# A change to a kernel

A Trainium2 kernel in raw Bass. Each change is traced through the code before it is run; then its result is given, and at the end why.

## The inputs

From the reference program:

~~~python
kernel_name = 'mk_decoder_preln_d2_seqx_r8_1ef056'
~~~

The reference program's inputs, by name, type and shape:

~~~text
x: float32 [4, 256, 128]
ctx_1024: float32 [4, 256, 128]
mask_BxS2_bk0: bool [4, 256]
L0_attn_in_proj_w: float32 [128, 772]
L0_attn_conv_w: float32 [512, 1, 4]
L0_attn_conv_b: float32 [512]
L0_attn_dt_bias: float32 [4]
L0_attn_A_log: float32 [4]
L0_attn_D: float32 [4]
L0_attn_norm_w: float32 [256]
L0_attn_out_proj_w: float32 [256, 128]
L0_xattn_ln_x_w: float32 [128]
L0_xattn_ln_x_b: float32 [128]
L0_xattn_ln_l_w: float32 [128]
L0_xattn_ln_l_b: float32 [128]
L0_xattn_Wq: float32 [128, 512]
L0_xattn_Wkv: float32 [128, 1024]
L0_xattn_q_scale: float32 [64]
L0_xattn_k_scale: float32 [64]
L0_xattn_Wo: float32 [512, 128]
L0_xattn_ln_o_w: float32 [128]
L0_xattn_ln_o_b: float32 [128]
L0_ffn_wf: float32 [128, 128]
L0_ffn_uf: float32 [128, 128]
L0_ffn_bf: float32 [128]
L0_ffn_wi: float32 [128, 128]
L0_ffn_ui: float32 [128, 128]
L0_ffn_bi: float32 [128]
L0_ffn_wc: float32 [128, 128]
L0_ffn_uc: float32 [128, 128]
L0_ffn_bc: float32 [128]
L0_ffn_wo: float32 [128, 128]
L0_ffn_uo: float32 [128, 128]
L0_ffn_bo: float32 [128]
L0_ffn_in_c: float32 [128]
L1_attn_qw: float16 [128, 128]
L1_attn_kw: float16 [128, 128]
L1_attn_vw: float16 [128, 128]
L1_attn_ow: float16 [128, 128]
L1_xattn_wq: float32 [128, 128]
L1_xattn_wk: float32 [128, 128]
L1_xattn_wv: float32 [128, 128]
L1_xattn_wo: float32 [128, 128]
L1_ffn_gate_w: float32 [16, 128]
L1_ffn_ws_in: float32 [128, 128]
L1_ffn_vs_in: float32 [128, 128]
L1_ffn_ws_out: float32 [128, 128]
L1_ffn_e_win: float32 [16, 128, 64]
L1_ffn_e_vin: float32 [16, 128, 64]
L1_ffn_e_wout: float32 [16, 64, 128]
~~~

## The kernel

This version passes the check below. Parts that the changes do not touch are left out, as marked.

~~~python
from contextlib import ExitStack
import concourse.bass as bass
from concourse import mybir
F32 = mybir.dt.float32
F16 = mybir.dt.float16
BF16 = mybir.dt.bfloat16
U8 = mybir.dt.uint8
U32 = mybir.dt.uint32
I32 = mybir.dt.int32
ALU = mybir.AluOpType
ACT = mybir.ActivationFunctionType
AX = mybir.AxisListType
P = 128
B = 4
S = 256
D = 128
NT = B * S // P
EPS = 1e-5
MH = 4
MC = 4
TAPS = 4
XH = 8
XD = 64
XC = 4
AH = 16
AD = 8
TOPC = 5
E = 16
TOPE = 4
HC = 9
PADE = E + 4
SPEC_M = [("in_w", 772), ("conv_w", 16), ("conv_b", 4), ("dt_bias", 4), ("a_log", 4), ("skip", 2), ("norm_w", 2), ("out_w", 256)]
SPEC_X = [("lnx_w", 1), ("lnx_b", 1), ("lnl_w", 1), ("lnl_b", 1), ("q_scale", 1), ("k_scale", 1), ("wq", 512), ("wkv", 1024), ("wo", 512),
          ("lno_w", 128), ("lno_b", 128), ("q_scale_row", 64), ("k_scale_row", 64)]
SPEC_F = [("wf", 128), ("uf", 128), ("wi", 128), ("ui", 128), ("wc", 128), ("uc", 128), ("wo", 128), ("uo", 128),
          ("bf", 1), ("bi", 1), ("bc", 1), ("bo", 1), ("in_c", 1)]
SPEC_A = [("qw", 128), ("kw", 128), ("vw", 128), ("ow", 128)]
SPEC_C = [("wq", 128), ("wk", 128), ("wv", 128), ("wo", 128)]
SPEC_E = [("gate", 16), ("ws_in", 128), ("vs_in", 128), ("e_win", 1024), ("e_vin", 1024), ("w_out", 1152)]
SPEC_K = [("ident", 128), ("ones", 128), ("tri", 128), ("gmask", 384), ("dft", 768), ("idft", 512), ("keep", 1), ("sixteen", 1),
          ("jmod", 8), ("bd", 128), ("permute", 128)]
SPEC_R = [("cos", 256), ("sin", 256)]
SPEC_H = [("ident", 128), ("selq1", 512), ("selq2", 512), ("selk1", 512), ("selk2", 512)]
SPEC_B = [("ident", 128), ("mask_row", 128), ("mask_col", 128), ("expand", 1024)]
def width(spec):
    return sum(n for _, n in spec)
def columns(tile, spec):
    at, out = 0, {}
    for name, n in spec:
        out[name] = tile[:, at:at + n]
        at += n
    return out
class Uses:
    def __init__(self, first):
        self.first = first
        self.number = {}
    def add(self, key):
        assert key not in self.number, key
        self.number[key] = len(self.number)
        return self.number[key]
def decoder(nc, io, stages=6):
    ctx = ExitStack()
    with ctx:
        def sb(name, shape, dt=F32):
            return ctx.enter_context(nc.sbuf_tensor(name, shape, dt))[:]
        def sem(name):
            return ctx.enter_context(nc.semaphore(name))
        ps = ctx.enter_context(nc.psum_tensor("ps", [P, 8 * 512], F32))
        for_act, for_vec = Uses(0), Uses(4)
        def pbank(uses, key, n=512):
            b = uses.first + uses.number[key] % 4
            return ps[:, b * 512:b * 512 + n]
# ... lines 73 to 83 left out
        stats = sb("stats", [P, 7, NT, 6])
        mv = sb("mv", [P, 7, NT, 2])
        rstd = sb("rstd", [P, 7, NT])
        rtmp = sb("rtmp", [P, 7, NT])
        half = sb("half", [P, 64])
        XTOP = 13664
        WA = 24128
        WB = 12800
        regA, regB = sb("regA", [P, WA]), sb("regB", [P, WB])
        class Carve:
            def __init__(self, region, size, at=0):
                self.region, self.size, self.at = region, size, at
            def f32(self, n):
                a = self.region[:, self.at:self.at + n]
                self.at += n
                assert self.at <= self.size, (self.at, self.size)
                return a
            def f16(self, n):
                return self.f32(n // 2).bitcast(F16)
            def bf16(self, n):
                return self.f32(n // 2).bitcast(BF16)
        a = Carve(regA, WA, XTOP)
        xc = a.f32(MC * 1024).rearrange("p (c t) -> p c t", c=MC)
        zs = a.f32(2 * 1024).rearrange("p (c t) -> p c t", c=2)
# ... lines 108 to 122 left out
        ow2 = a.f32(256).rearrange("p (c n) -> p c n", c=2)
        a = Carve(regA, XTOP)
        pT = a.f32(3 * 1024).rearrange("p (v k q) -> p v k q", v=3, k=4)
        q1 = a.f16(XH * 512).rearrange("p (h t) -> p h t", h=XH)
# ... lines 127 to 135 left out
        ort = a.f32(2 * NT).rearrange("p (v t) -> p v t", v=2)
        bb = Carve(regB, WB)
        kc = bb.f16(XH * 1024).rearrange("p (h t) -> p h t", h=XH)
        vac = bb.f32(NT * XC * 192).rearrange("p (t c n) -> p t c n", t=NT, c=XC)
# ... lines 140 to 145 left out
        shift = sb("shift", [P, 2])
        a = Carve(regA, WA, XTOP)
        w_a, w_c, w_r = a.f16(width(SPEC_A)), a.f32(width(SPEC_C)), a.f32(width(SPEC_R))
        w_h, w_b = a.f16(width(SPEC_H)), a.bf16(width(SPEC_B))
        A1, C1, R, KH, KB = columns(w_a, SPEC_A), columns(w_c, SPEC_C), columns(w_r, SPEC_R), columns(w_h, SPEC_H), columns(w_b, SPEC_B)
        above = a.at
        uh = a.f32(4 * 128).rearrange("p (g n) -> p g n", g=4)
        halfb = a.f32(2)
# ... lines 154 to 157 left out
        hT = cx.rearrange("p t n -> p (t n)").rearrange("p (t n) -> p t n", t=B)
        a = Carve(regA, XTOP)
        wa32 = a.f32(512)
        wrot = a.f32(256)
# ... lines 162 to 170 left out
        rec1 = a.f32(B * 32).rearrange("p (b q h) -> p b q h", b=B, q=2)
        a = Carve(regA, WA, above)
        oT1 = a.f32(2 * 256).rearrange("p (v n) -> p v n", v=2)
        pT1 = a.f32(3 * 1536).rearrange("p (v n) -> p v n", v=3)
        prod = w_m[:, 0:1024].rearrange("p (f n) -> p f n", f=2)
        qr = cx.rearrange("p t n -> p (t n)").rearrange("p (h b n) -> p h b n", h=2, b=B)
        sab = cnT.rearrange("p b s -> p (b s)").rearrange("p (f n) -> p f n", f=2)
        mbd = w_f[:, 0:512].rearrange("p (b h j) -> p b h j", b=B, h=16)
        a = Carve(w_x, width(SPEC_X))
        place = a.f32(B * 512).rearrange("p (b t h r) -> p b t h r", b=B, t=2, h=2)
        hit = a.f32(B * 5 * 8).rearrange("p (b k j) -> p b k j", b=B, k=5)
        hitw = a.f32(B * 5 * 8).rearrange("p (b k j) -> p b k j", b=B, k=5)
        trec = a.f32(B)
        tsum = a.f32(B)
        a = Carve(w_f, width(SPEC_F), 512)
        top, tope, delta, delf, roll = [a.f32(B * 8).rearrange("p (b n) -> p b n", b=B) for _ in range(5)]
        topi, delm = [a.f32(B * 8).rearrange("p (b n) -> p b n", b=B).bitcast(U32) for _ in range(2)]
        a = Carve(regA, XTOP)
        hid = a.f32(HC * 1024).rearrange("p (c t) -> p c t", c=HC)
        sil = a.f32(2 * 512).rearrange("p (v n) -> p v n", v=2)
        hmul = a.f32(2 * 512).rearrange("p (v n) -> p v n", v=2)
        gex = a.f32(NT * E).rearrange("p (t e) -> p t e", t=NT)
        gde = a.f32(NT * E).rearrange("p (t e) -> p t e", t=NT)
        gpad = a.f32(NT * PADE).rearrange("p (t e) -> p t e", t=NT)
        grep = a.f32(NT * PADE).rearrange("p (t e) -> p t e", t=NT)
        gtop = a.f32(NT * 8).rearrange("p (t e) -> p t e", t=NT)
        gfind = a.f32(NT * 8).rearrange("p (t e) -> p t e", t=NT)
        gsum = a.f32(NT)
        grec = a.f32(NT)
        comb = a.f32(NT * E).rearrange("p (t e) -> p t e", t=NT)
        comr = a.f32(2 * NT * E).rearrange("p (v t e) -> p v t e", v=2, t=NT)
        comb3 = a.bf16(NT * 48).rearrange("p (t s e) -> p t s e", t=NT, s=3)
        combT = a.bf16(1024)
        bb = Carve(regB, WB)
        w_e = bb.f32(width(SPEC_E))
        G = columns(w_e, SPEC_E)
        va1 = bb.f32(NT * AH * 32).rearrange("p (t h n) -> p t h n", t=NT, h=AH)
        kr = bb.f32(2 * 512).rearrange("p (h b n) -> p h b n", h=2, b=B)
        vr = bb.f32(2 * 512).rearrange("p (h b n) -> p h b n", h=2, b=B)
        vo = bb.f32(1024).rearrange("p (b n) -> p b n", b=B)
        pr = bb.f32(3 * 512).rearrange("p (f n) -> p f n", f=3)
        names = ["x_in", "m_in", "k_in", "c_in", "xw_in", "f_in", "a_in", "h_in", "r_in", "b_in", "c1_in", "e_in", "mask_in", "stored"]
        x_in, m_in, k_in, c_in, xw_in, f_in, a_in, h_in, r_in, b_in, c1_in, e_in, mask_in, stored = [sem(n) for n in names]
        act_full, act_free, vec_full, vec_free = sem("act_full"), sem("act_free"), sem("vec_full"), sem("vec_free")
        ln_var, ln_rstd, ln_rows, x_ready = sem("ln_var"), sem("ln_rstd"), sem("ln_rows"), sem("x_ready")
        half_set = sem("half_set")
        pool_step = sem("pool_step")
        vec_step = sem("vec_step")
        act_step = sem("act_step")
        block = ctx.enter_context(nc.Block())
        LN = {"mamba": 0, "ctx": 1, "lat": 2, "rec": 3, "attn": 4, "corr": 5, "moe": 6}
        ROW = {0: 0, 1: 1, 2: 0, 3: 1, 4: 0, 5: 1, 6: 0}
        ORDER = []
        for n, (p, c) in enumerate([(p, c) for p in range(2) for c in (2, 3, 4, 5, 0, 1)]):
            ORDER.append(("in", p, c))
            if n == 5:
                ORDER.append(("cum", 0, 0))
            ORDER.append(("context", n, 0) if n < B else ("value", 0, n - B))
        def each(step, s, b):
            return [(step, s, 2 * b), (step, s, 2 * b + 1)]
        ORDER += [("front", 0, 0)] + each("head", 0, 0) + [("decay", 0, 0)] + each("norm", 0, 0) + [("front", 1, 0)] + each("parts", 0, 0)
        ORDER += [("back", 0, 0)] + each("turn", 0, 0) + each("head", 0, 1) + [("decay", 1, 0)] + each("norm", 0, 1) + [("out", 0, 0)]
        ORDER += each("parts", 0, 1) + [("front", 2, 0)] + each("turn", 0, 1) + [("back", 1, 0), ("rows2", 0, 0), ("latent", 0, 0)]
        ORDER += each("head", 1, 0) + [("decay", 2, 0)] + each("norm", 1, 0) + [("out", 1, 0)] + each("parts", 1, 0) + [("front", 3, 0)]
        ORDER += each("turn", 1, 0) + [("back", 2, 0)] + each("head", 2, 0) + [("decay", 3, 0)] + each("norm", 2, 0)
        ORDER += [("out", 2, 0)] + each("parts", 2, 0) + [("rows2", 1, 0)] + each("value", 1, 0) + each("turn", 2, 0)
        BESIDE = {0: [("back", 3, 0)], 1: [("out", 3, 0)], 6: [("rows2", 2, 0)], 8: [("rows2", 3, 0), ("halves", 0, 0)]}
        for n in range(B * XH + 9):
            b, h = n // XH, n % XH
            k = b + 1
            if n < B * XH:
                ORDER.append(("sim", b, h))
            ORDER += BESIDE.get(n, [])
            if 1 <= b < 3:
                ORDER += {0: each("norm", 0, k), 1: each("parts", 0, k), 2: each("turn", 0, k)}.get(h, [])
            if k < B:
                ORDER += {0: [("latent", k, 0)], 2: each("norm", 1, k), 3: each("parts", 1, k), 4: each("turn", 1, k) + each("head", 2, k),
                          5: each("norm", 2, k), 6: each("parts", 2, k), 7: each("turn", 2, k) + each("value", 1, k)}.get(h, [])
            if 0 <= n - 2 < B * XH:
                ORDER.append(("pv", (n - 2) // XH, (n - 2) % XH))
            if k < B and h == 1:
                ORDER += each("head", 1, k)
            if b >= 1:
                ORDER += {3: [("result", b - 1, 0)], 4: [("rows3", b - 1, 0)]}.get(h, [])
                ORDER += {5: [("turn3", b - 1, 0)], 6: [("gates", b - 1, 0)], 7: [("cell", b - 1, 0)]}.get(h if b == B else h - 2, [])
            if 2 <= b <= B and h < 2:
                ORDER += [("gates", b - 2, 0)] if h == 0 else [("cell", b - 2, 0)]
            if b < 2 and h == 7:
                ORDER += each("head", 0, k + 1)
            if b == B:
                ORDER += {3: [("corr_rows", "k", i) for i in range(B)], 4: [("corr_rows", "v", i) for i in range(B)],
                          5: [("corr_vo", 0, 0)], 6: [("corr_spectra", 0, 0)]}.get(h, [])
        UNIT = {}
        for step, s, tile in ORDER:
            if step == "head":
                UNIT[s, tile] = len(UNIT)
        AORDER = [("row", 0, i) for i in range(4)] + [("stack", 0, 0)]
        for n in range(4 * B + 4):
            b, i = n // 4, n % 4
            if b + 1 < B:
                AORDER.append(("row", b + 1, i))
            if b < B:
                AORDER.append(("col", b, i))
            if 0 <= n - 1 < 4 * B:
                AORDER.append(("pv", (n - 1) // 4, (n - 1) % 4))
            if 0 <= n - 2 < 4 * B:
                AORDER.append(("back", (n - 2) // 4, (n - 2) % 4))
            if b + 1 < B and i == 3:
                AORDER.append(("stack", b + 1, 0))
            if n >= 4 and i == 2:
                AORDER.append(("turn", b - 1, 0))
            if n >= 4 and i == 3:
                AORDER.append(("out", b - 1, 0))
            if n >= 12:
                AORDER.append((("rows5", "turn5", "queries", "spectra", "delays", "weights", "mix", "out5")[n - 12], 0, 0))
        EORDER = [(step, p, 0) for step, p in (
            ("rows6", 0), ("rows5", 1), ("turn6", 0), ("turn5", 1), ("logits", 0), ("queries", 1))]
        EORDER += [("up", 0, 8), ("spectra", 1, 0), ("choice", 0, 0), ("delays", 1, 0), ("up", 0, 0), ("weights", 1, 0), ("up", 0, 1)]
        EORDER += [("mix", 1, 0), ("up", 0, 2), ("out5", 1, 0), ("up", 0, 3), ("rows6", 1, 0), ("up", 0, 4), ("turn6", 1, 0), ("logits", 1, 0)]
        EORDER += [("up", 0, 5), ("choice", 1, 0), ("up", 0, 6), ("up", 0, 7)] + [("up", 1, c) for c in (8, 0, 1)] + [("down", 0, 0), ("down", 0, 1)]
        EORDER += [("up", 1, c) for c in range(2, 8)] + [("down", 1, 2), ("down", 1, 3)]
        LORDER = AORDER + EORDER
        da_ready, conv_ready, w_ready, gated, ysq_ready = sem("da_ready"), sem("conv_ready"), sem("w_ready"), sem("gated"), sem("ysq_ready")
        tap_ready, lead_parts, parts_ready, q_scaled, ident16_set = sem("tap_ready"), sem("lead_parts"), sem("parts_ready"), sem("q_scaled"), sem("ident16_set")
        dt_abs, dt_log, ea_ready = sem("dt_abs"), sem("dt_log"), sem("ea_ready")
        den_ready, decay_ready, msq_ready, rms_ready = sem("den_ready"), sem("decay_ready"), sem("msq_ready"), sem("rms_ready")
        sq_ready, ssq_ready, rnk_ready = sem("sq_ready"), sem("ssq_ready"), sem("rnk_ready")
        val_ones, vac_mask, shift_ready = sem("val_ones"), sem("vac_mask"), sem("shift_ready")
        ovar_ready, orstd_ready = sem("ovar_ready"), sem("orstd_ready")
        cell_ready, gates_ready, halves_ready = sem("cell_ready"), sem("gates_ready"), sem("halves_ready")
        rope_ready, lead_ready, wa_ready, mneg_zero, mneg_ready, va1_ones = sem("rope_ready"), sem("lead_ready"), sem("wa_ready"), sem("mneg_zero"), sem("mneg_ready"), sem("va1_ones")
        place_zero, prod_ready, mbd_ready, corr_diff, corr_exp = sem("place_zero"), sem("prod_ready"), sem("mbd_ready"), sem("corr_diff"), sem("corr_exp")
        gpad_set, comb_ready = sem("gpad_set"), sem("comb_ready")
        res_ready, rest_ready = sem("res_ready"), sem("rest_ready")
        @block.tensor
        def _(pe):
            def act_bank(key):
                n = for_act.add(key)
                if n >= 4:
                    pe.wait_ge(act_free, n - 3)
                return pbank(for_act, key)
            def vec_bank(key):
                n = for_vec.add(key)
                if n >= 4:
                    pe.wait_ge(vec_free, n - 3)
                return pbank(for_vec, key)
            def act_has(key):
                pe.wait_ge(act_free, for_act.number[key] + 1)
            def vec_has(key):
                pe.wait_ge(vec_free, for_vec.number[key] + 1)
            def rows_turn(k, b):
                pe.wait_ge(ln_rows, 4 * k + b + 1)
                t = act_bank(("uT", k, b))
                for hf in range(2):
                    last = pe.transpose(t[:, hf * P:(hf + 1) * P], urow[ROW[k]][:, 2 * b + hf, :], ident)
                last.then_inc(act_full, 1)
            def values(s, tile):
                if s == 0:
                    act_has(("uT", 1, tile // 2))
                else:
                    vec_has(("uT", 2, tile // 2))
                t = act_bank(("xv", s, tile))
                pe.matmul(t, (cnT, uT[0])[s][:, tile // 2, tile % 2 * P:(tile % 2 + 1) * P], X0["wkv"][:, 512:1024],
                          start=True, stop=True).then_inc(act_full, 1)
            def head_rows(s, tile):
                u = UNIT[s, tile]
                if s == 0:
                    act_has(("uT", 1, tile // 2))
                else:
                    vec_has(("uT", 2, tile // 2))
                t = vec_bank(("kr", u))
                w = X0["wq"] if s == 2 else X0["wkv"][:, 0:512]
                pe.matmul(t, (uT[0] if s else cnT)[:, tile // 2, tile % 2 * P:(tile % 2 + 1) * P], w, start=True, stop=True).then_inc(vec_full, 1)
            def head_turn(s, tile):
                u = UNIT[s, tile]
                pe.wait_ge(parts_ready, u + 1)
                t = act_bank(("kT", u)).bitcast(F16)
                for h in range(XH):
                    last = pe.transpose(t[:, h * P:(h + 1) * P], parts[:, u % 2, h * P:(h + 1) * P], ident16)
                last.then_inc(act_full, 1)
                if s == 2:
                    t = act_bank(("qT", u)).bitcast(F16)
                    for c in range(XC):
                        last = pe.transpose(t[:, c * P:(c + 1) * P], parts[:, u % 2, 1024 + c * P:1024 + (c + 1) * P], ident16)
                    last.then_inc(act_full, 1)
            def corr_rows(name, b):
                t = act_bank(("cr", name, b))
                for hf in range(2):
                    src = (uT[1] if name == "q" else cT)[:, b, hf * P:(hf + 1) * P]
                    last = pe.matmul(t[:, hf * P:(hf + 1) * P], src, C1["w" + name], start=True, stop=True)
                last.then_inc(act_full, 1)
            def spectrum(f):
                t = act_bank(("fk", f))
                for hf in range(2):
                    at = hf * 384 + f * P
                    last = pe.matmul(t, K["dft"][:, at:at + P], kr[:, hf, :, :], start=(hf == 0), stop=(hf == 1))
                last.then_inc(act_full, 1)
# ... lines 368 to 377 left out
            for kind, b, c in ORDER:
                h = c
                if kind == "in":
                    t = vec_bank(("in", b, c)) if c >= 2 else act_bank(("in", b, c))
                    pe.matmul(t, M["in_w"][:, c * P:(c + 1) * P], uT[0][:, 2 * b:2 * b + 2, :], start=True, stop=True)\
                      .then_inc(vec_full if c >= 2 else act_full, 1)
                elif kind == "cum":
                    pe.wait_ge(da_ready, 1)
# ... lines 386 to 396 left out
                elif kind == "value":
                    if b == 0 and c == 0:
                        pe.wait_ge(xw_in, 16)
                    values(b, c)
# ... lines 401 to 446 left out
                elif kind == "latent":
                    pe.wait_ge(ln_rows, 4 * 2 + b + 1)
                    t = vec_bank(("uT", 2, b))
                    for hf in range(2):
# ... lines 451 to 502 left out
                elif kind == "turn3":
                    pe.wait_ge(ln_rows, 4 * 3 + b + 1)
                    t = vec_bank(("uT", 3, b))
                    for hf in range(2):
# ... lines 507 to 553 left out
            for p in range(2):
                for k in range(2):
                    pe.wait_ge(lead_ready, 2 * p + k + 1)
                    pe.wait_ge(rest_ready, 2 * p + k + 1)
                    for j in range(4):
                        t = act_bank(("st", p, k, j)) if k == 0 else vec_bank(("st", p, k, j))
                        for s in range(2):
                            sel = KH[("selq1", "selq2", "selk1", "selk2")[2 * k + s]][:, j * P:(j + 1) * P]
                            last = pe.matmul(t, sel, qh[:, k, s, p * 512:(p + 1) * 512], start=(s == 0), stop=(s == 1))
                        last.then_inc(vec_full if k else act_full, 1)
            for kind, b, i in LORDER:
                p, c, pair = b, i, (2 * b, 2 * b + 1)
# ... lines 566 to 717 left out
        def _(act):
            steps = 0
            def after(ins):
                nonlocal steps
                steps += 1
                ins.then_inc(act_step, 1)
                act.wait_ge(act_step, steps)
            def full(key):
                act.wait_ge(act_full, for_act.number[key] + 1)
            def vec_bank_full(key):
                act.wait_ge(vec_full, for_vec.number[key] + 1)
            def vec_bank_read(key):
                act.wait_ge(vec_free, for_vec.number[key] + 1)
            def copy_out(key, dst, src, scale=1.0):
                full(key)
                act.activation(dst, src, ACT.Copy, scale=scale).then_inc(act_free, 1)
            def copy_uT(k, b):
                copy_out(("uT", k, b), uT[ROW[k]][:, b, :], pbank(for_act, ("uT", k, b), S))
            def values(s, tile):
                key = ("xv", s, tile)
                full(key)
                dst = (val[:, tile % 4, :, :] if s else vac[:, tile, :, :]).rearrange("p c (s d) -> p c s d", s=3)[:, :, 0::2, :]
                act.activation(dst, pbank(for_act, key).rearrange("p (c s d) -> p c s d", c=XC, s=2), ACT.Copy,
                               scale=maskf[:, tile:tile + 1] if s == 0 else 1.0).then_inc(act_free, 1)
            def head_square(s, tile):
                u = UNIT[s, tile]
                vec_bank_full(("kr", u))
                if u >= 2:
                    act.wait_ge(parts_ready, u - 1)
                act.activation(sqr[:, u % 2, :], pbank(for_vec, ("kr", u)), ACT.Square).then_inc(sq_ready, 1)
            def head_lead(s, tile):
# ... lines 749 to 753 left out
                if u >= 2:
                    act.wait_ge(act_full, for_act.number[("qT", u - 2)] + 1 if ("qT", u - 2) in for_act.number else for_act.number[("kT", u - 2)] + 1)
                if s == 2:
                    rows = sqr[:, u % 2, :].rearrange("p (h d) -> p h d", h=XH).unsqueeze(2).broadcast_to([P, XH, 2, XD])
# ... lines 758 to 762 left out
            def head_turned(s, tile):
                u = UNIT[s, tile]
                at = (tile % 4 if s else tile) * P
                copy_out(("kT", u), (kc, kl, q1)[s][:, :, at:at + P], pbank(for_act, ("kT", u)).bitcast(F16).rearrange("p (h t) -> p h t", h=XH))
                if s == 2:
                    copy_out(("qT", u), q2[:, :, at:at + P], pbank(for_act, ("qT", u), 256).bitcast(F16).rearrange("p (c t) -> p c t", c=XC))
            def corr_rows(name, b):
                copy_out(("cr", name, b), {"q": qr, "k": kr, "v": vr}[name][:, :, b, :],
                         pbank(for_act, ("cr", name, b), 256).rearrange("p (h n) -> p h n", h=2))
# ... lines 772 to 779 left out
            def conv_silu():
                p, c = waiting.pop(0)
                vec_bank_read(("in", p, c))
                o = xc[:, c - 2, p * 512:(p + 1) * 512]
                act.activation(o, o, ACT.Silu).then_inc(conv_ready, 1)
            for kind, b, c in ORDER:
                h = c
                if kind == "in" and c >= 2:
                    key, k = ("in", b, c), c - 2
                    vec_bank_full(key)
                    act.activation(xc[:, k, b * 512:(b + 1) * 512], pbank(for_vec, key), ACT.Identity, bias=M["conv_b"][:, k:k + 1],
                                   scale=M["conv_w"][:, 4 * k + 3:4 * k + 4]).then_inc(tap_ready, 1)
                    waiting.append((b, c))
                    if len(waiting) > 2:
                        conv_silu()
# ... lines 795 to 857 left out
            if stages < 3:
                return
            for p in range(2):
                full(("h", p))
                act.activation(hT[:, 2 * p:2 * p + 2, :], pbank(for_act, ("h", p)).rearrange("p (t n) -> p t n", t=2), ACT.Tanh,
                               bias=F["bo"]).then_inc(act_free, 1)
            if stages < 4:
                return
            for p in range(2):
                for b in (2 * p, 2 * p + 1):
# ... lines 868 to 877 left out
            for kind, b, i in LORDER:
# ... lines 879 to 894 left out
                elif kind == "turn":
                    if b >= 2:
                        vec_bank_full(("out4", b - 2))
                    copy_out(("oT1", b), oT1[:, b % 2, :], pbank(for_act, ("oT1", b), 256))
                elif kind in ("turn5", "turn6"):
                    for b in pair:
                        copy_uT(int(kind[-1]), b)
                elif kind == "queries":
                    for b in pair:
                        corr_rows("q", b)
                elif kind == "weights":
                    act.wait_ge(corr_diff, p + 1)
                    act.activation(tope[:, 2 * p:2 * p + 2, 0:TOPC], delta[:, 2 * p:2 * p + 2, 0:TOPC], ACT.Exp).then_inc(corr_exp, 1)
                elif kind == "mix":
                    full(("mix", p))
                    if p == 0:
                        act.wait_ge(place_zero, 1)
                    mix = pbank(for_act, ("mix", p), 256).rearrange("p (b t g) -> p b t g", b=2, t=2)
                    for hf in range(2):
                        last = act.activation(place[:, 2 * p:2 * p + 2, :, hf, hf::2], mix, ACT.Copy)
                    last.then_inc(act_free, 1)
                elif kind == "logits":
                    full(("gl", p))
                    act.activation(gex[:, 4 * p:4 * p + 4, :], pbank(for_act, ("gl", p), 4 * E).rearrange("p (t e) -> p t e", t=4), ACT.Exp,
                                   scale=-1.0).then_inc(act_free, 1)
                elif kind == "up":
                    key = ("hin", p, c)
                    full(key)
                    if len(used) >= 2:
                        vec_bank_read(used[-2])
                    act.activation(sil[:, len(used) % 2, :], pbank(for_act, key), ACT.Silu).then_inc(act_free, 1)
                    used.append(("cw" if c < 8 else "vin", p, c))
        @block.vector
        def _(vec):
            steps = 0
            def after(ins):
                nonlocal steps
                steps += 1
                ins.then_inc(vec_step, 1)
                vec.wait_ge(vec_step, steps)
            def full(key):
                vec.wait_ge(vec_full, for_vec.number[key] + 1)
            def own(key):
                vec.wait_ge(vec_free, for_vec.number[key] + 1)
            def act_read(key):
                vec.wait_ge(act_free, for_act.number[key] + 1)
            def var(k, b, src):
                vec.bn_stats(stats[:, k, 2 * b, :], src[:, 2 * b, :])
                after(vec.bn_stats(stats[:, k, 2 * b + 1, :], src[:, 2 * b + 1, :]))
                vec.bn_aggr(mv[:, k, 2 * b, :], stats[:, k, 2 * b, :])
                vec.bn_aggr(mv[:, k, 2 * b + 1, :], stats[:, k, 2 * b + 1, :]).then_inc(ln_var, 1)
            def rows(k, b, src):
                vec.wait_ge(ln_rstd, 4 * k + b + 1)
                for t in (2 * b, 2 * b + 1):
                    last = vec.tensor_scalar(urow[ROW[k]][:, t, :], src[:, t, :], mv[:, k, t, 0:1], rstd[:, k, t:t + 1],
                                             ALU.subtract, ALU.mult)
                last.then_inc(ln_rows, 1)
            def residual(key, b):
                full(key)
                xb = x[:, 2 * b:2 * b + 2, :]
                vec.tensor_tensor(xb, xb, pbank(for_vec, key, 256).rearrange("p (t n) -> p t n", t=2), ALU.add).then_inc(vec_free, 1)
                own(key)
            vec.wait_ge(x_in, 16)
            for b in range(B):
                var(0, b, x)
            vec.wait_ge(c_in, 16)
            for b in range(B):
                rows(0, b, x)
            for b in range(B):
                var(1, b, cx)
            vec.wait_ge(m_in, 16)
            full("dt")
            vec.tensor_tensor(dtx, pbank(for_vec, "dt", 32).rearrange("p (t h) -> p t h", h=MH),
                              M["dt_bias"].unsqueeze(1).broadcast_to([P, NT, MH]), ALU.add).then_inc(vec_free, 1)
            own("dt")
            vec.scalar_tensor_tensor(out=dta, in0=dtx, scalar=-1.0, in1=dtx, op0=ALU.mult, op1=ALU.max).then_inc(dt_abs, 1)
            for b in range(B):
                rows(1, b, cx)
# ... lines 973 to 979 left out
            def head_sum(s, tile):
                u = UNIT[s, tile]
                vec.wait_ge(sq_ready, u + 1)
                vec.tensor_reduce(ssq[:, s, tile, :], sqr[:, u % 2, :].rearrange("p (h d) -> p h d", h=XH), AX.X, ALU.add).then_inc(ssq_ready, 1)
            def head_norm(s, tile):
                u = UNIT[s, tile]
                vec.wait_ge(rnk_ready, u + 1)
                full(("kr", u))
                row = sqr[:, u % 2, :].rearrange("p (h d) -> p h d", h=XH)
                vec.tensor_tensor(row, pbank(for_vec, ("kr", u)).rearrange("p (h d) -> p h d", h=XH),
                                  rnk[:, s, tile, :].unsqueeze(2).broadcast_to([P, XH, XD]), ALU.mult).then_inc(vec_free, 1)
                if s == 2:
                    own(("kr", u))
                    vec.tensor_tensor(row, row, qks[:].unsqueeze(1).broadcast_to([P, XH, XD]), ALU.mult).then_inc(q_scaled, 1)
            def head_rest(s, tile):
                u = UNIT[s, tile]
                vec.wait_ge(lead_parts, u + 1)
                if s == 2:
                    lead = parts[:, u % 2, 0:1024].rearrange("p (h s d) -> p h s d", h=XH, s=2)[:, :, 0, :]
                    vec.tensor_tensor(parts[:, u % 2, 1024:1536].rearrange("p (h d) -> p h d", h=XH),
                                      sqr[:, u % 2, :].rearrange("p (h d) -> p h d", h=XH), lead, ALU.subtract).then_inc(parts_ready, 1)
                else:
                    four = parts[:, u % 2, 0:1024].rearrange("p (c s d) -> p c s d", c=XC, s=4)
                    vec.tensor_tensor(four[:, :, 1:3, :], sqr[:, u % 2, :].rearrange("p (c s d) -> p c s d", c=XC, s=2), four[:, :, 0::3, :],
                                      ALU.subtract).then_inc(parts_ready, 1)
# ... lines 1005 to 1011 left out
            for kind, b, c in ORDER:
                h = c
                if kind == "in" and c >= 2:
                    k, key = c - 2, ("in", b, c)
                    taps += 1
# ... lines 1017 to 1069 left out
                elif kind == "out":
                    key = ("out0", b)
                    full(key)
                    vec.tensor_scalar(msq[:, 2 * b:2 * b + 2], pbank(for_vec, key)[:, 256:258], 1.0 / 256, EPS, ALU.mult, ALU.add).then_inc(msq_ready, 1)
                    vec.wait_ge(rms_ready, b + 1)
                    for t in range(2):
# ... lines 1076 to 1105 left out
                elif kind == "result":
# ... lines 1107 to 1111 left out
                    vec.bn_aggr(omv[:, 2 * b, :], ostat[:, 2 * b, :])
                    vec.bn_aggr(omv[:, 2 * b + 1, :], ostat[:, 2 * b + 1, :]).then_inc(ovar_ready, 1)
                    vec.wait_ge(orstd_ready, b + 1)
                    for q in range(2):
# ... lines 1116 to 1172 left out
            for kind, b, i in LORDER:
# ... lines 1174 to 1201 left out
                elif kind in ("rows5", "rows6"):
                    for b in pair:
                        rows(int(kind[-1]), b, x)
                elif kind == "spectra":
                    key, cols = ("fq", p), slice(p * S, (p + 1) * S)
                    full(key)
# ... lines 1208 to 1216 left out
                    vec.tensor_tensor(prod[:, 1, cols], sab[:, 1, cols], sab[:, 0, cols], ALU.subtract).then_inc(prod_ready, 1)
                elif kind == "delays":
                    key = ("corr", p)
                    full(key)
# ... lines 1221 to 1230 left out
                    after(vec.tensor_tensor(hit[:, two], delf[:, two, 0:TOPC].unsqueeze(3).broadcast_to([P, 2, TOPC, 8]),
                                            K["jmod"].unsqueeze(1).unsqueeze(1).broadcast_to([P, 2, TOPC, 8]), ALU.is_equal))
                elif kind == "weights":
                    vec.wait_ge(corr_exp, p + 1)
                    after(vec.tensor_reduce(tsum[:, two], tope[:, two, 0:TOPC], AX.X, ALU.add))
# ... lines 1236 to 1242 left out
                    last.then_inc(mbd_ready, 1)
                elif kind == "out5":
                    for b in pair:
                        residual(("out5", b), b)
                        var(6, b, x)
                elif kind == "choice":
                    act_read(("gl", p))
                    after(vec.tensor_scalar(gde[:, tiles], gex[:, tiles], 1.0, None, ALU.add))
                    vec.wait_ge(gpad_set, 1)
                    after(vec.reciprocal(gpad[:, tiles, 0:E], gde[:, tiles]))
                    for t in range(4 * p, 4 * p + 4):
                        last = vec.max(gtop[:, t, :], gpad[:, t, :])
                    after(last)
                    vec.tensor_copy(gfind[:, tiles, 0:TOPE], gtop[:, tiles, 0:TOPE])
                    after(vec.tensor_reduce(gsum[:, tiles], gtop[:, tiles, 0:TOPE], AX.X, ALU.add))
                    for t in range(4 * p, 4 * p + 4):
                        vec.match_replace(grep[:, t, :], gfind[:, t, :], gpad[:, t, :], 0.0)
                    after(vec.reciprocal(grec[:, tiles], gsum[:, tiles]))
                    share, rest = comb[:, tiles], comr[:, :, tiles]
                    after(vec.tensor_tensor(share, gpad[:, tiles, 0:E], grep[:, tiles, 0:E], ALU.subtract))
                    after(vec.tensor_tensor(share, share, grec[:, tiles].unsqueeze(2).broadcast_to([P, 4, E]), ALU.mult))
                    after(vec.tensor_copy(comb3[:, tiles, 0, :], share))
# ... lines 1265 to 1270 left out
                    vec.tensor_copy(combT[0:48, p * 512:(p + 1) * 512], pbank(for_vec, key, 256).bitcast(BF16)[0:48, :]).then_inc(vec_free, 1)
                elif kind == "up":
                    o = hid[:, c, p * 512:(p + 1) * 512]
                    full(("vin", p, c))
                    act_read(("hin", p, c))
                    if c == 8:
                        vec.tensor_tensor(o, sil[:, ups % 2, :], pbank(for_vec, ("vin", p, c)), ALU.mult).then_inc(vec_free, 1)
                    else:
                        vec.tensor_tensor(hmul[:, ups % 2, :], sil[:, ups % 2, :], pbank(for_vec, ("vin", p, c)), ALU.mult).then_inc(vec_free, 1)
                        full(("cw", p, c))
                        own(("vin", p, c))
                        vec.tensor_tensor(o, hmul[:, ups % 2, :], pbank(for_vec, ("cw", p, c)), ALU.mult).then_inc(vec_free, 1)
                    ups += 1
                elif kind == "down":
                    residual(("out6", c), c)
                    vec.sem_inc(res_ready, 1)
        @block.gpsimd
        def _(pool):
            steps = 0
            def after(ins):
                nonlocal steps
                steps += 1
                ins.then_inc(pool_step, 1)
                pool.wait_ge(pool_step, steps)
            def root(dst, tmp, src, n, eps, done):
                after(pool.tensor_scalar(tmp, src, eps, None, ALU.add))
                pool.tensor_tensor(dst, tmp, half[:, 0:n], ALU.pow).then_inc(done, 1)
            def norm_root(k, b):
                pool.wait_ge(ln_var, 4 * k + b + 1)
                root(rstd[:, k, 2 * b:2 * b + 2], rtmp[:, k, 2 * b:2 * b + 2], mv[:, k, 2 * b:2 * b + 2, 1], 2, EPS, ln_rstd)
            def head_root(s, tile):
                u = UNIT[s, tile]
                pool.wait_ge(ssq_ready, u + 1)
                after(pool.tensor_scalar(ssq[:, s, tile, :], ssq[:, s, tile, :], 1e-24, 1.0 / 1024, ALU.max, ALU.mult))
                pool.tensor_tensor(rnk[:, s, tile, :], ssq[:, s, tile, :], half[:, 0:XH], ALU.pow).then_inc(rnk_ready, 1)
            after(pool.memset(half[:], -0.5))
            for b in range(B):
                norm_root(0, b)
            for b in range(B):
                norm_root(1, b)
            pool.wait_ge(mask_in, 16)
            after(pool.tensor_copy(maskf, mask8[:]))
            pool.tensor_copy(vac[:, :, :, 64:128], maskf[:].unsqueeze(2).unsqueeze(3).broadcast_to([P, NT, XC, 64])).then_inc(vac_mask, 1)
            pool.memset(val[:, :, :, 64:128], 1.0).then_inc(val_ones, 1)
            for kind, b, c in ORDER:
                if kind == "head":
                    head_root(b, c)
                elif kind == "out":
                    pool.wait_ge(msq_ready, b + 1)
                    pool.tensor_tensor(rms[:, 2 * b:2 * b + 2], msq[:, 2 * b:2 * b + 2], half[:, 0:2], ALU.pow).then_inc(rms_ready, 1)
                    pool.wait_ge(ln_var, 4 * 2 + b + 1)
                    r, t, v = rstd[:, 2, 2 * b:2 * b + 2], rtmp[:, 2, 2 * b:2 * b + 2], mv[:, 2, 2 * b:2 * b + 2, 1]
                    after(pool.tensor_scalar(t, v, EPS, None, ALU.add))
                    after(pool.tensor_tensor(r, t, half[:, 0:2], ALU.pow))
                    after(pool.tensor_tensor(t, r, r, ALU.mult))
                    after(pool.tensor_tensor(t, t, v, ALU.mult))
                    after(pool.tensor_scalar(t, t, EPS, None, ALU.add))
                    after(pool.tensor_tensor(t, t, half[:, 0:2], ALU.pow))
                    pool.tensor_tensor(r, r, t, ALU.mult).then_inc(ln_rstd, 1)
                elif kind == "result":
                    pool.wait_ge(ovar_ready, b + 1)
                    root(ort[:, 1, 2 * b:2 * b + 2], ort[:, 0, 2 * b:2 * b + 2], omv[:, 2 * b:2 * b + 2, 1], 2, EPS, orstd_ready)
                    norm_root(3, b)
            if stages < 4:
                return
            for b in range(B):
                norm_root(4, b)
            for n in range(4):
                pool.wait_ge(lead_ready, n + 1)
                p, k = n // 2, n % 2
                pool.tensor_tensor(qh[:, k, 1, p * 512:(p + 1) * 512], rot[:, k, 0, :], qh[:, k, 0, p * 512:(p + 1) * 512], ALU.subtract)\
                    .then_inc(rest_ready, 1)
            after(pool.memset(mneg, 0.0))
            pool.sem_inc(mneg_zero, 1)
            pool.memset(va1[:, :, :, 2 * AD:32], 0.0)
            pool.memset(va1[:, :, :, AD:2 * AD], 1.0).then_inc(va1_ones, 1)
            after(pool.memset(place, 0.0))
            pool.sem_inc(place_zero, 1)
            for kind, b, i in LORDER:
                if kind == "out":
                    norm_root(5, b)
                elif kind == "out5":
                    for t in (2 * b, 2 * b + 1):
                        norm_root(6, t)
                if kind == "out" and b == B - 1:
                    after(pool.memset(gpad[:, :, E:PADE], -1.0))
                    after(pool.memset(gfind[:, :, TOPE:8], -1.0))
                    pool.sem_inc(gpad_set, 1)
        @block.sync
        def _(sp):
            for dst, src, done in ((x, "x", x_in), (w_k, "k", k_in), (w_m, "m", m_in), (cx, "ctx", c_in), (w_x, "xw", xw_in),
                                   (mask8, "mask", mask_in), (w_f, "f", f_in)):
                sp.dma_start(dst[:], io[src]).then_inc(done, 16)
            sp.wait_ge(ln_var, 4 * 2 + B)
            for dst, src, done in ((w_c, "c", c1_in), (w_a, "a", a_in), (w_r, "r", r_in), (w_h, "h", h_in), (w_b, "b", b_in)):
                sp.dma_start(dst, io[src]).then_inc(done, 16)
            if stages >= 6:
                sp.wait_ge(vec_full, for_vec.number[("out1", B - 1)] + 1)
                sp.dma_start(w_e, io["e"]).then_inc(e_in, 16)
            for b in range(B):
                sp.wait_ge(res_ready, b + 1 if stages >= 6 else 4)
                sp.dma_start(io["out"][:, 2 * b:2 * b + 2, :], x[:, 2 * b:2 * b + 2, :]).then_inc(stored, 16)
            sp.wait_ge(stored, 16 * B)
def program(nc, arrays, stages=6):
    io = {}
    for name, a in arrays.items():
        io[name] = nc.dram_tensor("in_" + name, a.shape, mybir.dt.from_np(a.dtype), kind="ExternalInput").ap()
    for name in ("x", "ctx"):
        io[name] = io[name].rearrange("b (h p) d -> p (b h) d", p=P)
    out = nc.dram_tensor("out_rows", (B, S, D), F32, kind="ExternalOutput").ap()
    io["out"] = out.rearrange("b (h p) d -> p (b h) d", p=P)
    decoder(nc, io, stages)
def kernel(**inputs):
# ... lines 1384 to 1388 left out
    def pack(spec, parts):
        cols = []
        for name, n in spec:
            a = parts[name]
            assert a.size in (P * n, n), (name, a.shape)
            cols.append(a.reshape(P, n) if a.size == P * n else np.broadcast_to(a.reshape(1, n), (P, n)))
        return np.ascontiguousarray(np.concatenate(cols, axis=1))
    def chunks(a):
        return a.reshape(-1, P, a.shape[1]).transpose(1, 0, 2)
    def col(a):
        return a.reshape(-1, P).T
    m = "L0_attn_"
    mamba = pack(SPEC_M, {
# ... lines 1402 to 1405 left out
    cross = pack(SPEC_X, {
        "lnx_w": w[m + "ln_x_w"].reshape(P, 1), "lnx_b": w[m + "ln_x_b"].reshape(P, 1), "lnl_w": w[m + "ln_l_w"].reshape(P, 1),
        "lnl_b": w[m + "ln_l_b"].reshape(P, 1), "q_scale": np.tile(w[m + "q_scale"], 2).reshape(P, 1), "k_scale": np.tile(w[m + "k_scale"], 2).reshape(P, 1),
        "wq": w[m + "Wq"], "wkv": w[m + "Wkv"], "wo": chunks(w[m + "Wo"]), "lno_w": w[m + "ln_o_w"], "lno_b": w[m + "ln_o_b"],
        "q_scale_row": w[m + "q_scale"], "k_scale_row": w[m + "k_scale"]})
    m = "L0_ffn_"
    rec = pack(SPEC_F, {n: w[m + n].T if w[m + n].ndim == 2 else w[m + n].reshape(P, 1) for n, _ in SPEC_F})
    attn = pack(SPEC_A, {n: w["L1_attn_" + n] for n, _ in SPEC_A})
    corr = pack(SPEC_C, {n: w["L1_xattn_" + n] for n, _ in SPEC_C})
# ... lines 1415 to 1434 left out
    freq = np.tile(np.repeat(freq, 2, axis=0), (AH, 1))
# ... lines 1436 to 1465 left out
~~~

## The check

Each version is built for the chip and then run in the instruction-level simulator with its race detector on. The run must end, and the outputs must be finite and agree with the reference within bounds. A version can fail by a data race, a semaphore race, a deadlock, NaN or inf, wrong values, a read of memory that it has not written, or a refusal by the build. The simulator fills memory that was never written with NaN and refuses most reads of bytes that still belong to an earlier tile. The race detector takes semaphore waits and drains, with what follows from them, as order. Queue order serves between TensorE's matmuls and transposes, except in the row-tile case below; on another engine it does not order a compute instruction's write after an earlier compute instruction's read, whatever the distance. It also counts as data races, when nothing orders them, two engines on one PSUM bank and 32-partition quadrant, reads included; two matmuls from different row tiles of one tiling mode into one bank and quadrant; and two Pool instructions in which different Q7 cores both read or both write the same 16 partitions, the cores being counted from each operand's start partition. A wait on an engine's compute instruction covers its earlier compute instructions. Most reads of SBUF or PSUM bytes last written under another tensor's name are refused, padding included.

## Change 1, to the kernel above

~~~diff
--- before.py
+++ after.py
@@ -189,6 +189,7 @@
         hid = a.f32(HC * 1024).rearrange("p (c t) -> p c t", c=HC)
         sil = a.f32(2 * 512).rearrange("p (v n) -> p v n", v=2)
         hmul = a.f32(2 * 512).rearrange("p (v n) -> p v n", v=2)
+        a = Carve(regA, WA, above + 5120)
         gex = a.f32(NT * E).rearrange("p (t e) -> p t e", t=NT)
         gde = a.f32(NT * E).rearrange("p (t e) -> p t e", t=NT)
         gpad = a.f32(NT * PADE).rearrange("p (t e) -> p t e", t=NT)
@@ -213,7 +214,9 @@
         x_in, m_in, k_in, c_in, xw_in, f_in, a_in, h_in, r_in, b_in, c1_in, e_in, mask_in, stored = [sem(n) for n in names]
         act_full, act_free, vec_full, vec_free = sem("act_full"), sem("act_free"), sem("vec_full"), sem("vec_free")
         ln_var, ln_rstd, ln_rows, x_ready = sem("ln_var"), sem("ln_rstd"), sem("ln_rows"), sem("x_ready")
-        half_set = sem("half_set")
+        ln6_var, ln6_rstd, ln6_rows = sem("ln6_var"), sem("ln6_rstd"), sem("ln6_rows")
+        def norm_count(k, b):
+            return b + 1 if k == 6 else 4 * k + b + 1
         pool_step = sem("pool_step")
         vec_step = sem("vec_step")
         act_step = sem("act_step")
@@ -281,14 +284,13 @@
                 AORDER.append(("turn", b - 1, 0))
             if n >= 4 and i == 3:
                 AORDER.append(("out", b - 1, 0))
-            if n >= 12:
-                AORDER.append((("rows5", "turn5", "queries", "spectra", "delays", "weights", "mix", "out5")[n - 12], 0, 0))
-        EORDER = [(step, p, 0) for step, p in (
-            ("rows6", 0), ("rows5", 1), ("turn6", 0), ("turn5", 1), ("logits", 0), ("queries", 1))]
-        EORDER += [("up", 0, 8), ("spectra", 1, 0), ("choice", 0, 0), ("delays", 1, 0), ("up", 0, 0), ("weights", 1, 0), ("up", 0, 1)]
-        EORDER += [("mix", 1, 0), ("up", 0, 2), ("out5", 1, 0), ("up", 0, 3), ("rows6", 1, 0), ("up", 0, 4), ("turn6", 1, 0), ("logits", 1, 0)]
-        EORDER += [("up", 0, 5), ("choice", 1, 0), ("up", 0, 6), ("up", 0, 7)] + [("up", 1, c) for c in (8, 0, 1)] + [("down", 0, 0), ("down", 0, 1)]
-        EORDER += [("up", 1, c) for c in range(2, 8)] + [("down", 1, 2), ("down", 1, 3)]
+            AORDER += [(step, 0, 0) for step in {
+                12: ["rows5", "turn5"], 13: ["queries", "spectra"], 14: ["delays"], 15: ["weights"], 16: ["mix", "out5"], 17: ["rows6"],
+                18: ["turn6", "logits"], 19: ["choice"]}.get(n, [])]
+        EORDER = [("rows5", 1, 0), ("up", 0, 8), ("turn5", 1, 0), ("up", 0, 0), ("queries", 1, 0), ("spectra", 1, 0), ("up", 0, 1), ("delays", 1, 0)]
+        EORDER += [("up", 0, 2), ("weights", 1, 0), ("up", 0, 3), ("mix", 1, 0), ("out5", 1, 0), ("up", 0, 4), ("up", 0, 5), ("rows6", 1, 0)]
+        EORDER += [("up", 0, 6), ("turn6", 1, 0), ("logits", 1, 0), ("up", 0, 7), ("choice", 1, 0), ("down", 0, 0), ("down", 0, 1)]
+        EORDER += [("up", 1, c) for c in (8, *range(8))] + [("down", 1, 2), ("down", 1, 3)]
         LORDER = AORDER + EORDER
         da_ready, conv_ready, w_ready, gated, ysq_ready = sem("da_ready"), sem("conv_ready"), sem("w_ready"), sem("gated"), sem("ysq_ready")
         tap_ready, lead_parts, parts_ready, q_scaled, ident16_set = sem("tap_ready"), sem("lead_parts"), sem("parts_ready"), sem("q_scaled"), sem("ident16_set")
@@ -319,7 +321,7 @@
             def vec_has(key):
                 pe.wait_ge(vec_free, for_vec.number[key] + 1)
             def rows_turn(k, b):
-                pe.wait_ge(ln_rows, 4 * k + b + 1)
+                pe.wait_ge(ln6_rows if k == 6 else ln_rows, norm_count(k, b))
                 t = act_bank(("uT", k, b))
                 for hf in range(2):
                     last = pe.transpose(t[:, hf * P:(hf + 1) * P], urow[ROW[k]][:, 2 * b + hf, :], ident)
@@ -942,13 +944,13 @@
                 vec.bn_stats(stats[:, k, 2 * b, :], src[:, 2 * b, :])
                 after(vec.bn_stats(stats[:, k, 2 * b + 1, :], src[:, 2 * b + 1, :]))
                 vec.bn_aggr(mv[:, k, 2 * b, :], stats[:, k, 2 * b, :])
-                vec.bn_aggr(mv[:, k, 2 * b + 1, :], stats[:, k, 2 * b + 1, :]).then_inc(ln_var, 1)
+                vec.bn_aggr(mv[:, k, 2 * b + 1, :], stats[:, k, 2 * b + 1, :]).then_inc(ln6_var if k == 6 else ln_var, 1)
             def rows(k, b, src):
-                vec.wait_ge(ln_rstd, 4 * k + b + 1)
+                vec.wait_ge(ln6_rstd if k == 6 else ln_rstd, norm_count(k, b))
                 for t in (2 * b, 2 * b + 1):
                     last = vec.tensor_scalar(urow[ROW[k]][:, t, :], src[:, t, :], mv[:, k, t, 0:1], rstd[:, k, t:t + 1],
                                              ALU.subtract, ALU.mult)
-                last.then_inc(ln_rows, 1)
+                last.then_inc(ln6_rows if k == 6 else ln_rows, 1)
             def residual(key, b):
                 full(key)
                 xb = x[:, 2 * b:2 * b + 2, :]
@@ -1296,8 +1298,8 @@
                 after(pool.tensor_scalar(tmp, src, eps, None, ALU.add))
                 pool.tensor_tensor(dst, tmp, half[:, 0:n], ALU.pow).then_inc(done, 1)
             def norm_root(k, b):
-                pool.wait_ge(ln_var, 4 * k + b + 1)
-                root(rstd[:, k, 2 * b:2 * b + 2], rtmp[:, k, 2 * b:2 * b + 2], mv[:, k, 2 * b:2 * b + 2, 1], 2, EPS, ln_rstd)
+                pool.wait_ge(ln6_var if k == 6 else ln_var, norm_count(k, b))
+                root(rstd[:, k, 2 * b:2 * b + 2], rtmp[:, k, 2 * b:2 * b + 2], mv[:, k, 2 * b:2 * b + 2, 1], 2, EPS, ln6_rstd if k == 6 else ln_rstd)
             def head_root(s, tile):
                 u = UNIT[s, tile]
                 pool.wait_ge(ssq_ready, u + 1)
@@ -1346,16 +1348,15 @@
             pool.memset(va1[:, :, :, AD:2 * AD], 1.0).then_inc(va1_ones, 1)
             after(pool.memset(place, 0.0))
             pool.sem_inc(place_zero, 1)
+            after(pool.memset(gpad[:, :, E:PADE], -1.0))
+            after(pool.memset(gfind[:, :, TOPE:8], -1.0))
+            pool.sem_inc(gpad_set, 1)
             for kind, b, i in LORDER:
                 if kind == "out":
                     norm_root(5, b)
                 elif kind == "out5":
-                    for t in (2 * b, 2 * b + 1):
-                        norm_root(6, t)
-                if kind == "out" and b == B - 1:
-                    after(pool.memset(gpad[:, :, E:PADE], -1.0))
-                    after(pool.memset(gfind[:, :, TOPE:8], -1.0))
-                    pool.sem_inc(gpad_set, 1)
+                    norm_root(6, 2 * b)
+                    norm_root(6, 2 * b + 1)
         @block.sync
         def _(sp):
             for dst, src, done in ((x, "x", x_in), (w_k, "k", k_in), (w_m, "m", m_in), (cx, "ctx", c_in), (w_x, "xw", xw_in),
~~~

### Trace

1. Hunks in order.
- H1: `gex` through `combT` move to `Carve(regA, WA, above + 5120)`; `hid`, `sil`, `hmul` stay at 0.
- H2: `half_set` goes; `ln6_var`, `ln6_rstd`, `ln6_rows` and `norm_count` come in.
- H3: pair-0 steps move earlier in AORDER (n=12..19, now including rows6, turn6, logits, choice); EORDER is rewritten. Bank numbering changes.
- H4 to H6: `rows_turn`, `var`, `rows`, `norm_root` use the ln6 semaphores for k=6.
- H7: the `gpad`/`gfind` memsets and `gpad_set` move ahead of the Pool LORDER loop.

2. Space of H1. `above` = 13664 + w_a 256 + w_c 512 + w_r 512 + w_h (128+2048)/2 = 1088 + w_b (384+1024)/2 = 704, giving 16736. `oT1` 512 plus `pT1` 4608 is 5120, so the carve starts at 21856. Sizes: gex 128, gde 128, gpad 160, grep 160, gtop 64, gfind 64, gsum 8, grec 8, comb 128, comr 256, comb3 192, combT 512, total 1808. The end is 23664 ≤ 24128, and the assert holds. `half_set` is not used in any printed line. Two semaphores more, net.

3. Who else owns 21856..23664? The first carve at XTOP (`xc` ... `ow2`) likely covers it; these are Mamba buffers. The carve `uh`, `halfb` starts at `above` and continues in lines 154 to 157, left out; it would need over 4600 further words to reach 21856. gpad lies at 22112..22272 and gfind at 22496..22560. The memsets come after Pool waits `lead_ready` 4, `ln_var` 20 (norm_root(4,3)) and, earlier, `ln_var` 12, the same wait the SP uses before loading `w_c` over the Mamba bytes. DVE reads are covered by these later DVE increments. `lead_ready` follows the TensorE work of layer 1, which follows the Mamba matmuls in queue order. Same tensor name `regA`, so no foreign-name read. Both memsets use `after`, and `sem_inc(gpad_set)` follows the wait. Ordered.

4. New order, with out(b) at n=4b+7: out0 n=7, out1 n=11, rows5/turn5(0) n=12, queries/spectra n=13, delays 14, out2 then weights at n=15, mix/out5(0) n=16, rows6(0) 17, turn(3), turn6, logits at 18, out3 then choice(0) at 19.

5. Counts on `ln_var`, `ln_rstd`, `ln_rows`. k=0..4 give 20. out0 gives 21, out1 22; rows(5,0) waits 21, rows(5,1) 22; both met at n=12. out2 gives 23 and out3 24. In the old numbering var(6,0) at n=16 would have taken 24; now it goes to `ln6_var` = 1, 2. Pool order: norm_root(5,2), (6,0), (6,1), (5,3) waiting `ln_var` 24, (6,2), (6,3). This matches the DVE order out2, out5(0), out3, out5(1). rows(5,2), rows(5,3) wait `ln_rstd` 23, 24; `ln_rows` reaches 23, 24 there. ln6 counts 1, 2 at n=16..18 and 3, 4 at pair 1. Each semaphore has one incrementing engine, in order. The literal waits `ln_rows, 4*2+b+1`, `4*3+b+1`, `ln_var, 4*2+B` concern k<4 and are unchanged.

6. `urow[0]`, `uT[0]` reuse. rows(6,0..1) writes `urow[0]` tiles 0..3, last read by the k=4 transposes; DVE has since waited `vec_full` on later TensorE work. copy_uT(6,b) at n=18 writes `uT[0][:, 0:2]` after `act_full` of its own transpose, which covers earlier TensorE readers. Does attention still read `uT[0]` batches 0, 1 after n=18? Remaining attention steps are out(3) only; its TensorE lines are left out, and it concerns batch 3.

7. `hid`, `sil`, `hmul` (0..11264) overlay part of `wa32`...`rec1`, the attention buffers. The first "up" is ("up",0,8), after rows5(1) in EORDER. Before, it came six steps after the end of AORDER. ACT writes `sil` after `full(("hin",0,8))`, a TensorE instruction after out(3), covering all TensorE attention reads. ACT's own earlier reads: do they have an order? The hin matmul takes an act bank with `act_free >= n-3`, covering ACT only up to four uses back. ACT's attention work in LORDER reads PSUM and writes SBUF; its last attention step is oT1(3) copy at n=18, consumed by TensorE out4(3), so covered through TensorE. DVE attention reads, back(3,3) at n=17, feed TensorE turn(3) at n=18. DVE's `hid` write waits `full(("vin",0,8))`, later than that. Pool's `rot`/`qh` reads feed `rest_ready`, waited by TensorE. Closed by these chains.

8. Logits and `w_e`. TensorE logits(0) now runs at n=18, using `G["gate"]`, loaded after `vec_full` of ("out1",3), a stage-2 use long before. The `e_in` wait sits in TensorE lines 566 to 717, left out; the diff does not move it. If tied to logits p==0 it travels with the step. Logits remains the first `w_e` reader, as before.

9. Choice and `combT`. choice(0) at n=19 comes before ("up",0,0), which needs cw. choice(1) precedes ("up",1,0). On TensorE, choice waits `comb_ready`; DVE choice needs ACT `gex` from logits, already issued. No cycle: DVE at n=19 runs out3 (needs out4(3), issued before choice on TensorE; var only, no Pool wait), then choice(0).

10. Bank rings. act_bank waits `act_free >= n-3`, needing ACT to free use n-4, which ACT handles in the same LORDER. ACT "up" waits `vec_bank_read(used[-2])`, a DVE step two ups earlier; DVE reaches it given earlier TensorE steps. Sequence ("up",0,8), turn5(1): TensorE turn5 waits `ln_rows` 23, 24 from DVE rows5(1), first in EORDER. out5(1) adds two vec uses after mix(1); ("up",0,3) used vin and cw before; DVE frees in order. No wait points forward in LORDER.

11. Shared scratch between pairs: `prod`, `sab` by columns p; `hit`, `tope`, `place` by `two`. `qr` lives in `cx` and `sab` in `cnT`, `prod` in `w_m`; pair 0 queries and spectra move one or two trips earlier (n=13), still after the recurrent stage. `hT` in `cx` was consumed before k=4. `place_zero` is waited at mix(0), now n=16; Pool set it before the loop. `corr_diff`, `corr_exp`, `mbd_ready` counts stay p+1.

12. Down steps. ("down",0,0..1) follow ("up",0,7) and choice(1); residual writes `x` tiles 0..3, last read by rows(6,0..1) at n=17, with `after`/`own` waits on DVE between. `res_ready` counts 1..4 in batch order. Tiles 4..7: rows5(1) reads, then out5(1) residual writes after `full(out5)`, whose chain passes through `ln_rows`; rows6(1) reads before down(1,2). Ordered.

13. Weighing. Space fits at 23664; semaphore counts agree with the new order; no backward wait was found. The riskiest new access is the early `gpad`/`gfind` memset into words from 22112, closed by `pool.wait_ge(lead_ready, n + 1)` and the carve offset `above + 5120`; next is the earlier `sil`/`hid` write, closed by `full(key)` on hin. Residual risk lies in left-out TensorE and carve lines. The forecast is a pass.

Verdict before the run: it passes the check (chance of passing: 70 in 100).

### Result

The version passed the check.

## Why change 1 passed

A near version deadlocked:

~~~text
DeadlockException: Deadlock detected!
simulate(): machine quiescent with 33 timeline(s) still parked — deadlock:
  core 0 I-2404: parked on SemWait { wait: SyncWait { sync_type: semaphore, id: 120, ant_name: Some("ln_rows"), wait_mode: sem_ge_imm, wait_value: Some(25), wait_reg: None }, receive_overhead_ns: 12 }
  core 0 I-3481: parked on SemWait { wait: SyncWait { sync_type: semaphore, id: 114, ant_name: Some("act_full"), wait_mode: sem_ge_imm, wait_value: Some(249), wait_reg: None }, receive_overhead_ns: 8 }
[cut]
~~~

From that version to this one:

~~~diff
--- before.py
+++ after.py
@@ -215,5 +215,7 @@
         act_full, act_free, vec_full, vec_free = sem("act_full"), sem("act_free"), sem("vec_full"), sem("vec_free")
         ln_var, ln_rstd, ln_rows, x_ready = sem("ln_var"), sem("ln_rstd"), sem("ln_rows"), sem("x_ready")
-        half_set = sem("half_set")
+        ln6_var, ln6_rstd, ln6_rows = sem("ln6_var"), sem("ln6_rstd"), sem("ln6_rows")
+        def norm_count(k, b):
+            return b + 1 if k == 6 else 4 * k + b + 1
         pool_step = sem("pool_step")
         vec_step = sem("vec_step")
@@ -320,5 +322,5 @@
                 pe.wait_ge(vec_free, for_vec.number[key] + 1)
             def rows_turn(k, b):
-                pe.wait_ge(ln_rows, 4 * k + b + 1)
+                pe.wait_ge(ln6_rows if k == 6 else ln_rows, norm_count(k, b))
                 t = act_bank(("uT", k, b))
                 for hf in range(2):
@@ -943,11 +945,11 @@
                 after(vec.bn_stats(stats[:, k, 2 * b + 1, :], src[:, 2 * b + 1, :]))
                 vec.bn_aggr(mv[:, k, 2 * b, :], stats[:, k, 2 * b, :])
-                vec.bn_aggr(mv[:, k, 2 * b + 1, :], stats[:, k, 2 * b + 1, :]).then_inc(ln_var, 1)
+                vec.bn_aggr(mv[:, k, 2 * b + 1, :], stats[:, k, 2 * b + 1, :]).then_inc(ln6_var if k == 6 else ln_var, 1)
             def rows(k, b, src):
-                vec.wait_ge(ln_rstd, 4 * k + b + 1)
+                vec.wait_ge(ln6_rstd if k == 6 else ln_rstd, norm_count(k, b))
                 for t in (2 * b, 2 * b + 1):
                     last = vec.tensor_scalar(urow[ROW[k]][:, t, :], src[:, t, :], mv[:, k, t, 0:1], rstd[:, k, t:t + 1],
                                              ALU.subtract, ALU.mult)
-                last.then_inc(ln_rows, 1)
+                last.then_inc(ln6_rows if k == 6 else ln_rows, 1)
             def residual(key, b):
                 full(key)
@@ -1297,6 +1299,6 @@
                 pool.tensor_tensor(dst, tmp, half[:, 0:n], ALU.pow).then_inc(done, 1)
             def norm_root(k, b):
-                pool.wait_ge(ln_var, 4 * k + b + 1)
-                root(rstd[:, k, 2 * b:2 * b + 2], rtmp[:, k, 2 * b:2 * b + 2], mv[:, k, 2 * b:2 * b + 2, 1], 2, EPS, ln_rstd)
+                pool.wait_ge(ln6_var if k == 6 else ln_var, norm_count(k, b))
+                root(rstd[:, k, 2 * b:2 * b + 2], rtmp[:, k, 2 * b:2 * b + 2], mv[:, k, 2 * b:2 * b + 2, 1], 2, EPS, ln6_rstd if k == 6 else ln_rstd)
             def head_root(s, tile):
                 u = UNIT[s, tile]
~~~

The weak place is the new order of layer norms 5 and 6. The rule comes from the code: a wait for `4 * k + b + 1` names the increment of norm `k`, batch `b` only if the increments arrive in that order. "out" steps fall at n = 7, 11, 15, 19, while `out5` now falls at 16, `rows6` at 17 and `turn6` at 18.

The near version shared the counters. `ln_rows` stands at 22 after `rows5` of pair 0, and `rows6` can lift it to 24 at most, yet `rows_turn(6, 0)` waits for 25. That matches I-2404, parked on `ln_rows` 25, a value that among the printed waits only `k` = 6, `b` = 0 gives; I-3481 on `act_full` likely waits for its transpose. By hand count (not run), VectorE stops earlier: `rows(6, 0, x)` needs `ln_rstd` 25, hence `norm_root(6, 1)`, which needs `ln_var` 26 from "out" at n = 19, behind it in VectorE's queue. This takes one `ln_var` increment per "out" step, whose lines are left out.

`return b + 1 if k == 6 else 4 * k + b + 1`, with `ln6_var`, `ln6_rstd` and `ln6_rows`, gives norm 6 its own counts 1 to 4. The original kernel shared counters safely because `out5` followed "out" at n = 19 and `("rows5", 1)` preceded `("turn6", 0)`, whose wait for 26 in turn stood ahead of `("turn5", 1)` on TensorE. The pass is the simulator's; a chip was not run.

The trace in hindsight. Step 5 decided it: it recounted `ln_var`, `ln_rstd` and `ln_rows` under the new order and saw that `var(6, 0)` would have taken count 24 on the shared semaphore. Step 13 named the early `gpad` memset as the riskiest place, whereas the near version broke on step 5's counts. The sums 16736, 21856, 1808 and 23664 recount correctly. Steps 3, 5, 6, 7, 8, 9 and 11 rested on left-out lines: the `uh` carve, VectorE's "out" step, TensorE's LORDER body and the `e_in` wait. The result settles those doubts for the simulator only.

To carry over. When steps are reordered across stages that share a counting semaphore with waits computed from stage and batch index, list the increments in the new queue order and check that each wait value is reached by instructions that do not stand behind the wait.
